# A change to a kernel

A Trainium2 kernel in raw Bass. Each change is traced through the code before it is run; then its result is given, and at the end why.

## The inputs

The reference program's inputs, by name, type and shape:

~~~text
x: float32 [4, 256, 128]
ctx_1024: float32 [4, 1601, 128]
mask_Bx1xSxS2_if1: int32 [4, 1, 256, 1601]
L0_xattn_Wqkv: float32 [384, 128]
L0_xattn_Wout: float32 [128, 128]
L0_xattn_b_out: float32 [128]
L0_xattn_Wgate: float32 [128, 128]
L0_xattn_b_gate: float32 [128]
L0_xattn_gamma: float32 [128]
L0_xattn_beta: float32 [128]
L0_ffn_weight: float32 [128, 128]
L0_ffn_aux_weight1: float32 [128, 128]
L0_ffn_aux_weight2: float32 [128, 128]
L0_ffn_bias: float32 [128]
L1_xattn_wq: float32 [128, 128]
L1_xattn_bq: float32 [128]
L1_xattn_wk: float32 [128, 128]
L1_xattn_bk: float32 [128]
L1_xattn_wv: float32 [128, 128]
L1_xattn_bv: float32 [128]
L1_xattn_wo: float32 [128, 128]
L1_xattn_bo: float32 [128]
L1_ffn_gate_W: float32 [128, 8]
L1_ffn_gate_b: float32 [8]
L1_ffn_expert_W: float32 [8, 128, 128]
L1_ffn_expert_b: float32 [8, 128]
~~~

## The kernel

This version passes the check below. Parts that the changes do not touch are left out, as marked.

~~~python
from contextlib import ExitStack, contextmanager
import concourse.bass as bass
from concourse import mybir
import numpy as np
NB, SQ, SK, D = 4, 256, 1601, 128
H, HD = 16, 8
E = 8
NT = NB * SQ
TS = 124
KT = (SK + TS - 1) // TS
LAST = SK - TS * (KT - 1)
ROWS = SK // KT
SKP = TS * KT
HG = 4
NG = H // HG
BASIS, WIN = 128, 12
# ... lines 17 to 23 left out
RUNS = [(t, min(t + 2, 13)) for t in range(0, 13, 2)]
# ... lines 25 to 27 left out
ACC = 4
# ... lines 29 to 42 left out
def stage(nc, G, carried=()):
    used = list(carried)
    def sem(name):
        used.append(nc.alloc_semaphore(name=f"{name}_again"))
# ... lines 47 to 51 left out
CHUNKS = [(0, 1), (1, 5), (5, 9), (9, KT)]
NC = len(CHUNKS)
CHUNK_KEYS = [(TS * t0, min(TS * t1, SK)) for t0, t1 in CHUNKS]
LOW, HIGH = 6, 7
# ... lines 56 to 67 left out
    def of(self, bank, *what):
        return self.number[(bank, *what)]
KEY_OFFSETS = (0, 3, 5)
def keys_at(j, slot):
# ... lines 72 to 78 stand in the diff
        if slot - at in KEY_OFFSETS[:KEY_STEPS[n]]:
            return b, n, KEY_OFFSETS.index(slot - at)
    return None
def sample_at(j):
    return (35, 37, 39) if j == 0 else (33, 35, 37) if j < NB - 1 else (34, 37, 40)
SPREAD_X_AT = ((0, 14), (0, 17))
# ... lines 85 to 91 stand in the diff
    first = sum(sum(LOOKS[i]) for i in LOOKS if i < j)
    ahead, after = LOOKS.get(j, (0, 0))
    return range(first, first + ahead), range(first + ahead, first + ahead + after)
# ... lines 95 to 104 left out
def main_path(nc, G):
    ps, checks = G["ps"], G["checks"]
    kst, qst, ident, ones_mean = G["k_side"], G["q_side"], G["ident"], G["ones_mean"]
    UB, NJ = KT * NG, 2 * NB
    with ExitStack() as ctx:
        def sb(name, shape, dt=F32):
            return ctx.enter_context(nc.sbuf_tensor(name, shape, dt))
        sems = []
        def sem(name):
            sems.append(nc.alloc_semaphore(name=name))
            return sems[-1]
# ... lines 116 to 123 left out
        oacc = sb("out_sums", [128, 2 * 512])
# ... lines 125 to 169 left out
        TT = SQ // 128
        es, ep, erank, comb = (sb(n, [128, TT, E]) for n in ("gate_scores", "gate_p", "rank", "comb"))
        etop, etot = sb("gate_top", [128, TT]), sb("gate_total", [128, TT])
        ecmp, etie = sb("compare", [128, TT, E, E]), sb("ties", [128, TT, E, E])
        comb_t = sb("comb_t", [E, SQ])
        est, emv, comb_r = sb("e_stats", [128, TT, 6]), sb("e_mean_var", [128, TT, 2]), sb("comb_rstd", [128, TT, E])
        y = sb("y", [128, 2, TT, D])
        side = SideBanks()
        made, seen = ({bank: sem(f"side{bank}_{what}") for bank in (LOW, HIGH)} for what in ("filled", "read"))
        (x_in, xrest_in, xtok_in, xtok_rest_in, w0_in, beta_in, ident_in, wk1_in, q_tab_in, pick_in, q2_in, late_in, expert_in, r_out, r_in, rt_in, tok_all_in,
         v0_out, q0_out, q_in, k1_in, v1_in, shift_in, shift2_in, mask_in, out_sem) = (sem(n) for n in (
            "x_in", "x_rest_in", "x_tok_in", "x_tok_rest_in", "w0_in", "beta_in", "ident_in", "wk1_in", "q_tab_in", "pick_in", "q2_in", "late_in",
            "expert_in", "r_out", "r_in", "rt_in", "tok_all_in", "v0_out", "q0_out", "q_in", "k1_in", "v1_in", "shift_in", "shift2_in", "mask_in", "out_sem"))
# ... lines 183 to 195 left out
        (scores_ready, probs_ready, probs_used, sums_copied, mask_seen, zeroed, den_ready, den_below, den_inside, batch_done,
         all_inside, checked) = (sem(n) for n in (
            "scores_ready", "probs_ready", "probs_used", "sums_copied", "mask_seen", "zeroed", "den_ready", "den_below", "den_inside",
            "batch_done", "all_inside", "checked"))
        (resid, sq_ready, post_pow, o_diff, gated, q1_hi, q1_rest, q1_mid, q1_lo, bz_summed, folds, gate_exp, gate_step,
         expert_sum) = (sem(n) for n in (
# ... lines 202 to 210 stand in the diff
        QL = 16 * len(TERMS)
        N_EXPERT = 5
        GATE_STEPS = 18
        redo_of = {}
        def read_redo(eng):
            eng.wait_ge(lowest_ready, 1)
            return eng.value_load(G["redo"][0:1, 0:1], min_val=0, max_val=1)
# ... lines 218 to 228 left out
        def place_first_queries(eng, part, which):
            rows = [r for r in range(len(TERMS)) if TERMS[r][0] == part]
            for i in which:
                eng.dma_start(qst[rows[i]::HD, query_slot(0), :, :], qp[:, part, columns(0)]).then_inc(q_in, 16)
        def last_values(n):
            return (HIGH, LOW)[KEY_STEPS[n] - 2], n
        def place_far_keys(eng, slot, n):
            k_0, k_1 = ((0, TS), (TS, 5 * TS), (5 * TS, SKP), (0, SKP))[n]
            for i, r in enumerate(FAR):
                eng.dma_start(kst[r::HD, slot, :, k_0:k_1], G["far_k"][i, :, k_0:k_1].unsqueeze(1).broadcast_to((2 * HD, H8, k_1 - k_0)))\
                   .then_inc(far_k_in[n], 16)
        def tensor_program(pe):
# ... lines 241 to 262 left out
            def spread_rstd(bank, n):
                for t in range(*CHUNKS[n]):
                    r = rows_of(t)
                    at = TS * (t - CHUNKS[n][0])
# ... lines 267 to 300 left out
            def keys(b, n, k):
                (t0, t1), (k_0, k_1) = CHUNKS[n], CHUNK_KEYS[n]
                w = k_1 - k_0
                if k == 0:
                    pe.wait_ge(cn_ready, NC * b + n + 1)
                    fill(LOW, "k0", b, n)
                    pe.matmul(ps[:, LOW, 0:w], w0c[:, 2, :], cn[:, k_0:k_1], start=True, stop=True).then_inc(made[LOW], 1)
                    fill(HIGH, "k1", b, n)
                    if b == 0 and n == 0:
                        pe.wait_ge(wk1_in, 16)
                    pe.matmul(ps[:, HIGH, 0:w], wk1[:], ct[:, k_0:k_1], start=True, stop=True).then_inc(made[HIGH], 1)
                else:
                    bank, tiles = (HIGH, LOW)[k - 1], range(t0 + 2 * (k - 1), min(t0 + 2 * k, t1))
                    fill(bank, "v", b, n)
                    for i, t in enumerate(tiles):
                        r = rows_of(t)
                        last = pe.matmul(ps[0:r, bank, 2 * D * i:2 * D * i + 2 * D], ct[:, TS * t:TS * t + r],
                                         wvv.rearrange("p l d -> p (l d)"), start=True, stop=True)
                    last.then_inc(made[bank], 1)
# ... lines 320 to 351 left out
            def scores(u):
# ... lines 353 to 355 left out
                at = slice(TS * t, TS * t + width)
# ... lines 357 to 373 left out
                for i in range(2):
                    for half, bank in enumerate(banks):
                        rows = slice(HALF * half, HALF * half + HALF)
                        last = pe.matmul(ps[0:width, bank, SQ * i:SQ * (i + 1)], kst[rows, j % 2, 2 * g + i, at],
                                         qst[rows, query_slot(j, run), 2 * g + i, :], start=i == 0, stop=True, skip_group_check=True)
                if bias:
                    for half, bank in enumerate(banks):
                        rows = slice(HALF * half, HALF * half + HALF)
                        last = pe.matmul(ps[0:width, bank, :].rearrange("p (i n) -> p i n", n=SQ)[:, :, first_near(run):first_near(run) + NEAR],
                                         G["bias_w"][rows, at], near[rows, t:t + 1, :].broadcast_to((HALF, 2, NEAR)),
                                         start=False, stop=True, skip_group_check=True)
                last.then_inc(scores_ready, 1)
            def values(u):
                j, t, g = u // UB, u % UB // NG, u % NG
# ... lines 388 to 396 left out
                if t == 0 and g % 2 == 0 and j:
                    pe.wait_ge(sums_copied, 2 * (j - 1) + g // 2 + 1)
                for i, h in enumerate(GROUP[g]):
                    last = pe.matmul(ps[32 * i:32 * i + VC, ACC + g // 2, SQ * (g % 2):SQ * (g % 2) + SQ],
                                     v[0:rows, j % 2, t, h, :], p[0:rows, u % 4, SQ * i:SQ * (i + 1)],
                                     start=t == 0 and g % 2 == 0, stop=t == KT - 1, skip_group_check=True)
# ... lines 403 to 408 stand in the diff
                    fill(bank, "pick", j)
                    for g in range(NG):
                        last = pe.matmul(ps[32 * g:32 * g + 32, bank, 0:SQ], G["pick"][:, k, :], oacc[:, g * SQ:(g + 1) * SQ],
# ... lines 412 to 473 left out
            def expert(b, t, banks):
                for i, bank in enumerate(banks):
                    last = pe.matmul(ps[:, bank, :], x[:, b * SQ + 128 * t:b * SQ + 128 * t + 128],
                                     ew[:, 4 * i:4 * i + 4, :].rearrange("p e d -> p (e d)"), start=True, stop=True)
                    last.then_inc(made[bank] if bank in made else last_made, 1)
            def experts(b, k):
# ... lines 480 to 484 left out
                elif k == 1:
# ... lines 486 to 491 left out
                    pe.wait_ge(gw_centred, 1)
# ... lines 493 to 497 left out
                elif k == 2:
                    if b < NB - 1:
                        pe.wait_ge(gate_step, GATE_STEPS * b + 17)
                    else:
                        pe.wait_ge(comb_ready, 1)
# ... lines 503 to 506 left out
                elif k == 3:
                    pe.wait_ge(seen[HIGH], side.of(HIGH, "comb", b))
# ... lines 509 to 567 left out
            spread_rstd(ACC, 2).then_inc(r_spread, 1)
# ... lines 569 to 576 left out
            spread_rstd(ACC + 1, 3).then_inc(r_spread, 1)
# ... lines 578 to 600 left out
        def sync_program(sp):
# ... lines 602 to 607 left out
            def store_rstd(b):
                sp.wait_ge(rs_ready, b + NC)
                sp.dma_start(G["r_dram"][b].rearrange("(p t) -> p t", t=KT), rs_row[:]).then_inc(r_out, 16)
            def load_rstd(b):
                sp.wait_ge(r_out, 16 * b)
                sp.wait_ge(made[LOW], side.of(LOW, "k0", b - 1, NC - 1))
                sp.dma_start(cn[:], G["r_dram"][b:b + 1, 0:SK].broadcast_to((128, SK))).then_inc(r_in, 16)
# ... lines 615 to 619 left out
            def place_keys(b, n, which=(0, 1, 2)):
                c, s = NC * b + n, n % 2
                k_0, k_1 = CHUNK_KEYS[n]
                if n == 0 and b > 1:
                    sp.wait_ge(scores_ready, UB * (b - 1))
                for part in which:
                    sp.wait_ge((hi0, mid0, lo0)[part], c + 1)
                    for r in range(len(TERMS)):
                        if TERMS[r][1] == part:
                            sp.dma_start(kst[r::HD, b % 2, :, k_0:k_1], kp0[:, s, part, 0:k_1 - k_0]).then_inc(k_in[n], 16)
            def load_queries_of(j):
# ... lines 631 to 634 left out
                if j > 1:
                    sp.wait_ge(scores_ready, UB * (j - 1))
# ... lines 637 to 646 left out
            def place_far(j, run):
                slot, which = query_slot(j, run), run if j < NB else len(RUNS)
                if run > 1:
                    sp.wait_ge(scores_ready, UB * j + NG * RUNS[run - 2][1])
# ... lines 651 to 662 left out
            def load_second_values(j):
# ... lines 664 to 668 left out
                sp.wait_ge(probs_used, UB * (j - 1))
# ... lines 670 to 678 left out
                    sp.dma_start(qst[row:row + 1, query_slot(j, run), :, :], shift[H8 * half:H8 * half + H8, :]).then_inc(done, 16)
            def store_output(b):
# ... lines 681 to 690 stand in the diff
                k_0, k_1 = CHUNK_KEYS[n]
                sp.dma_start(k_table[:, 2 * k_0:2 * k_1], G["k_table"][:, 2 * k_0:2 * k_1]).then_inc(table_in[n], 16)
# ... lines 693 to 707 left out
            place_keys(0, 0)
# ... lines 709 to 715 left out
            place_keys(0, 1)
# ... lines 717 to 719 left out
            place_keys(0, 2)
            store_rstd(1)
            place_far(0, 3)
            load_rstd_tiles(1)
            load_rstd(1)
            place_keys(0, 3)
# ... lines 726 to 730 left out
            place_keys(1, 0)
            place_keys(1, 1)
# ... lines 733 to 742 stand in the diff
                place_far(j, 2)
                load_queries_of(j + 1)
                place_far(j + 1, 0)
                place_keys(j + 1, 0)
# ... lines 747 to 763 stand in the diff
                    load_second_keys(j + 1, range(0, 3))
                    load_queries_of(j + 1)
# ... lines 766 to 782 left out
                        sp.dma_start(dst[:], src).then_inc(expert_in, 16)
                if j > NB:
# ... lines 785 to 795 stand in the diff
                    pool.wait_ge(mask_seen, i)
                b, (c, k_0, k_1) = i // 4, MASK_PIECES[i % 4]
# ... lines 798 to 838 left out
            def post_power(k):
                if k < 2 * NB:
                    pool.wait_ge(seen[HIGH], side.of(HIGH, "var", k))
                else:
                    pool.wait_ge(e_var, k - 2 * NB + 1)
# ... lines 844 to 850 left out
            def rank_last():
                S4 = (128, TT, E, E)
                pool.wait_ge(rank_step, 1)
                pool.tensor_tensor(etie[:], etie[:], lower[:].unsqueeze(1).broadcast_to(S4), ALU.mult).then_inc(rank_step, 1)
# ... lines 855 to 866 stand in the diff
                pool.memset(v[:, slot].rearrange("p t h c -> p (t h c)"), 1.0).then_inc(values_set, 1)
            def high_parts(n):
# ... lines 869 to 914 left out
            for b in range(1, NB):
                for n in range(NC):
                    norm_context(b, n)
                if b == 2:
                    look_at_mask(0)
# ... lines 920 to 931 stand in the diff
                    for k in range(2):
                        post_power(2 * (b - 2) + k)
            query_parts(1)
            for j in range(NB - 1, NJ - 1):
# ... lines 936 to 943 left out
                        if i + 1 < 4 * NB:
                            look_at_mask(i + 1)
# ... lines 946 to 953 stand in the diff
                act.wait_ge(scores_ready, u + 1)
                if u >= 4:
                    act.wait_ge(probs_used, u - 3)
# ... lines 957 to 982 left out
            def middle_of_second(b, n):
# ... lines 984 to 986 left out
                act.activation(kp1[:, s, 1, 0:w], k1[:, s, 0:w], ACT.Copy).then_inc(mid1, 1)
            def high_of_first(n):
                w = CHUNK_KEYS[n][1] - CHUNK_KEYS[n][0]
                act.wait_ge(k0_full, n + 1)
                act.activation(kp0[:, n, 0, 0:w], ka[:, n, 0:w], ACT.Copy).then_inc(hi0, 1)
            def middle_of_first(n):
                w = CHUNK_KEYS[n][1] - CHUNK_KEYS[n][0]
                act.wait_ge(rest0, n + 1)
                act.activation(kp0[:, n, 1, 0:w], ka[:, n, 0:w], ACT.Copy).then_inc(mid0, 1)
            def high_queries(k):
                cols = slice(0, SQ) if k == 0 else slice(SQ, NT)
                act.wait_ge(q_full, (1, 3)[k])
                act.activation(qp[:, 0, cols], q[:, cols], ACT.Copy).then_inc(q_hi, 1)
            def middle_queries(k):
                cols = slice(0, SQ) if k == 0 else slice(SQ, NT)
                act.wait_ge(q_rest, k + 1)
                act.activation(qp[:, 1, cols], q[:, cols], ACT.Copy).then_inc(q_mid, 1)
# ... lines 1004 to 1048 left out
            act.activation(w0c[:, 0:4, :].rearrange("p i d -> p (i d)"), ps[:, LOW, :], ACT.Copy).then_inc(seen[LOW], 1)
# ... lines 1050 to 1069 left out
            for u in range(NJ * UB):
                exp(u)
                j, i = u // UB, u % UB
                load_bulk(j, i)
                for lag, part in ((2, second_keys), (6, middle_of_second)):
                    key = keys_at(*divmod(u - lag, UB))
# ... lines 1076 to 1080 left out
                    middle_queries(1)
                if gate_at(j, i - 3) in (0, 4):
# ... lines 1083 to 1092 stand in the diff
            redo_of["ACT"] = read_redo(act)
        def vector_program(dve):
# ... lines 1095 to 1194 left out
            def copy_turned_rstd(b):
                dve.wait_ge(made[HIGH], side.of(HIGH, "rstd", b))
                dve.tensor_copy(rs[0:TS, b % 2, :], ps[0:TS, HIGH, 0:KT]).then_inc(seen[HIGH], 1)
                dve.wait_ge(seen[HIGH], side.of(HIGH, "rstd", b))
            def rotate_keys(b, n):
                c, s = NC * b + n, n % 2
                k_0, k_1 = CHUNK_KEYS[n]
                w = k_1 - k_0
                dve.wait_ge(table_in[n], 16)
                if c >= 2:
                    dve.wait_ge(lo0, max(c - 1, 2))
                dve.wait_ge(made[LOW], side.of(LOW, "k0", b, n))
                dve.scalar_tensor_tensor(out=ka[:, s, 0:w], in0=ps[:, LOW, 0:w], scalar=beta_cols[:, 2:3], in1=k_table[:, 2 * k_0:2 * k_0 + w],
                                         op0=ALU.add, op1=ALU.mult)
                if c:
                    dve.wait_ge(k0_full, c)
                for to in range(0, 128, 32):
                    at = to ^ 32
                    last = dve.scalar_tensor_tensor(out=kb[to:to + 32, 0:w], in0=ps[at:at + 32, LOW, 0:w], scalar=beta_cols[at:at + 32, 2:3],
                                                    in1=k_table[at:at + 32, 2 * k_0 + w:2 * k_1], op0=ALU.add, op1=ALU.mult)
                last.then_inc(seen[LOW], 1)
            def high_part(b, n):
                c, s = NC * b + n, n % 2
                w = CHUNK_KEYS[n][1] - CHUNK_KEYS[n][0]
                b2, n2 = chunk_before(b, n, 2)
                dve.wait_ge(k_in[n2], QL * (b2 + 1))
                dve.wait_ge(k0_out[s], 16 * (c // 2))
                dve.wait_ge(k0_full, c + 1)
                dve.tensor_copy(kp0[:, s, 0, 0:w], ka[:, s, 0:w]).then_inc(hi0, 1)
            def middle_part(b, n):
                c, s = NC * b + n, n % 2
                w = CHUNK_KEYS[n][1] - CHUNK_KEYS[n][0]
                dve.wait_ge(rest0, c + 1)
                dve.tensor_copy(kp0[:, s, 1, 0:w], ka[:, s, 0:w]).then_inc(mid0, 1)
            def both_values(b, n, k):
                c, s = NC * b + n, n % 2
                t0, t1 = CHUNKS[n]
                if k == 0:
                    if c >= 2:
                        dve.wait_ge(v1_out[s], 16 * (c // 2))
                    else:
                        dve.wait_ge(values_set, 2)
                    if n == 0 and b == 1:
                        dve.wait_ge(values_set, 3)
                    if n == 0 and b > 1:
                        dve.wait_ge(probs_used, UB * (b - 1))
                        dve.wait_ge(v0_out, 16 * (b - 1))
                bank, a0, a1 = (HIGH, LOW)[k], t0 + 2 * k, min(t0 + 2 * k + 2, t1)
                if a1 == KT and a1 - a0 > 1:
                    pieces = ((a0, a1 - 1), (a1 - 1, a1))
                else:
                    pieces = ((a0, a1),)
                dve.wait_ge(made[bank], side.of(bank, "v", b, n))
                for p0, p1 in pieces:
                    r, nt = rows_of(p1 - 1), p1 - p0
                    at = 2 * D * (p0 - a0)
                    both = ps[0:r, bank, at:at + 2 * D * nt].rearrange("p (t l h d) -> p t l h d", l=2, h=H, d=HD)
                    dve.tensor_tensor(v[0:r, b % 2, p0:p1, :, 0:HD], both[:, :, 0],
                                      rs[0:r, b % 2, p0:p1].unsqueeze(2).unsqueeze(3).broadcast_to((r, nt, H, HD)), ALU.mult)
                    last = dve.tensor_copy(v1s[0:r, s, p0 - t0:p1 - t0, :, 0:HD], both[:, :, 1])
                last.then_inc(seen[bank], 1)
            def keys(b, n):
                rotate_keys(b, n)
                both_values(b, n, 0)
                high_part(b, n)
                if KEY_STEPS[n] > 2:
                    both_values(b, n, 1)
                middle_part(b, n)
            def look_at_mask(i):
                _, k_0, k_1 = MASK_PIECES[i % 4]
                dve.wait_ge(mask_in, 16 * (i + 1))
                at = 2 * NB + i
                dve.tensor_reduce(checks[:, at:at + 1], mask_q[:, 0:k_1 - k_0], AX.X, ALU.min, apply_absolute_value=True)\
                   .then_inc(mask_seen, 1)
            def sample_maxima(j, c):
                for half_, bank in enumerate((2 * c, 2 * c + 1) if j == 0 else (LOW, HIGH)):
# ... lines 1271 to 1282 left out
            def copy_sums(j):
                if j:
# ... lines 1285 to 1291 stand in the diff
                dve.wait_ge(made[LOW], side.of(LOW, "pick", j))
                dve.wait_ge(den_ready, j + 1)
# ... lines 1294 to 1297 left out
            def check_sums(j):
                check_range(j)
                check_finite(j)
# ... lines 1301 to 1377 left out
            def token_norm(b):
                dve.wait_ge(made[HIGH], side.of(HIGH, "xt", b))
                for t in range(TT):
                    dve.bn_stats(est[:, t, :], ps[:, HIGH, 128 * t:128 * t + 128]).then_inc(e_stats, 1)
                dve.wait_ge(e_stats, TT * (b + 1))
                for t in range(TT):
                    dve.bn_aggr(emv[:, t, :], est[:, t, :]).then_inc(e_aggr, 1)
                dve.wait_ge(e_aggr, TT * (b + 1))
                dve.tensor_scalar(prs[:], emv[:, :, 1], EPS, None, ALU.add).then_inc(e_var, 1)
                if b > 1:
                    dve.wait_ge(out_sem, 16 * TT * (b - 1))
                dve.tensor_copy(y[:, b % 2], ps[:, HIGH, 0:SQ].rearrange("p (t d) -> p t d", d=D)).then_inc(seen[HIGH], 1)
            def centre_experts():
# ... lines 1391 to 1397 left out
                dve.sem_inc(gw_centred, 1)
            def choose(b):
                def bc(a, shape):
                    return a.broadcast_to(shape)
                first = GATE_STEPS * b
# ... lines 1403 to 1411 left out
                dve.wait_ge(gate_step, first + 1)
                dve.tensor_reduce(etop[:], es[:], AX.X, ALU.max).then_inc(gate_step, 1)
                dve.wait_ge(gate_step, first + 2)
# ... lines 1415 to 1417 left out
                dve.wait_ge(gate_step, first + 4)
                dve.reciprocal(etot[:], etot[:]).then_inc(gate_step, 1)
                dve.wait_ge(gate_step, first + 5)
                dve.tensor_tensor(ep[:], ep[:], bc(etot[:].unsqueeze(2), S3), ALU.mult).then_inc(gate_step, 1)
                dve.wait_ge(gate_step, first + 6)
# ... lines 1423 to 1425 left out
                dve.wait_ge(gate_step, first + 8)
                dve.tensor_tensor(etie[:], etie[:], bc(lower[:].unsqueeze(1), S4), ALU.mult).then_inc(gate_step, 1)
                dve.wait_ge(gate_step, first + 9)
                dve.tensor_tensor(ecmp[:], ecmp[:], etie[:], ALU.add).then_inc(gate_step, 1)
                dve.wait_ge(gate_step, first + 10)
                dve.tensor_reduce(erank[:], ecmp[:], AX.X, ALU.add).then_inc(gate_step, 1)
                dve.wait_ge(gate_step, first + 11)
                dve.tensor_scalar(erank[:], erank[:], 2.0, None, ALU.is_lt).then_inc(gate_step, 1)
                dve.wait_ge(gate_step, first + 12)
                dve.scalar_tensor_tensor(out=comb[:], in0=ep[:], scalar=0.1, in1=erank[:], op0=ALU.max, op1=ALU.mult)\
                   .then_inc(gate_step, 1)
                dve.wait_ge(gate_step, first + 13)
                dve.tensor_reduce(etot[:], comb[:], AX.X, ALU.add).then_inc(gate_step, 1)
                dve.wait_ge(gate_step, first + 14)
                dve.reciprocal(etot[:], etot[:]).then_inc(gate_step, 1)
                dve.wait_ge(gate_step, first + 15)
                dve.tensor_scalar(etot[:], etot[:], 0.5, None, ALU.mult).then_inc(gate_step, 1)
                dve.wait_ge(gate_step, first + 16)
                dve.tensor_tensor(comb[:], comb[:], bc(etot[:].unsqueeze(2), S3), ALU.mult).then_inc(gate_step, 1)
                dve.wait_ge(gate_step, first + 17)
                dve.tensor_tensor(comb_r[:], comb[:], bc(prs[:].unsqueeze(2), S3), ALU.mult).then_inc(gate_step, 1)
                dve.wait_ge(made[HIGH], side.of(HIGH, "comb", b))
                dve.tensor_copy(comb_t[:], ps[0:E, HIGH, 0:SQ]).then_inc(seen[HIGH], 1)
            def choose_last():
# ... lines 1450 to 1452 left out
                first = GATE_STEPS * b
# ... lines 1454 to 1461 left out
                dve.wait_ge(gate_step, first + 1)
                dve.tensor_reduce(etop[:], es[:], AX.X, ALU.max).then_inc(gate_step, 1)
                dve.wait_ge(gate_step, first + 2)
                dve.tensor_tensor(comb[:], es[:], bc(etop[:].unsqueeze(2), S3), ALU.subtract).then_inc(gate_step, 1)
                dve.wait_ge(gate_step, first + 3)
                dve.tensor_scalar(es[:], comb[:], -87.0, None, ALU.max).then_inc(gate_step, 1)
                dve.wait_ge(gate_step, first + 4)
                other, own = bc(es[:].unsqueeze(2), (128, TT, E, E)), bc(es[:].unsqueeze(3), (128, TT, E, E))
                dve.tensor_tensor(etie[:], other, own, ALU.is_equal).then_inc(rank_step, 1)
                dve.tensor_tensor(ecmp[:], other, own, ALU.is_gt).then_inc(rank_step, 1)
                dve.tensor_scalar(half_prs[:], prs[:], 0.5, None, ALU.mult).then_inc(prs_halved, 1)
# ... lines 1473 to 1475 left out
                dve.tensor_reduce(etot[:], ep[:], AX.X, ALU.add).then_inc(last_step, 1)
                dve.wait_ge(seen[HIGH], side.of(HIGH, "least"))
                dve.tensor_scalar(G["redo"][:], lowest[:], 0.5, None, ALU.is_lt).then_inc(lowest_ready, 1)
                dve.wait_ge(last_step, 1)
                dve.reciprocal(etot[:], etot[:]).then_inc(last_step, 1)
                dve.wait_ge(last_step, 2)
                dve.tensor_tensor(ep[:], ep[:], bc(etot[:].unsqueeze(2), S3), ALU.mult).then_inc(last_step, 1)
                dve.wait_ge(last_step, 3)
                dve.tensor_scalar(ep[:], ep[:], 0.1, None, ALU.max).then_inc(last_step, 1)
                dve.wait_ge(rank_step, 4)
                dve.tensor_reduce(erank[:], ecmp[:], AX.X, ALU.add).then_inc(last_step, 1)
                dve.wait_ge(last_step, 5)
                dve.scalar_tensor_tensor(out=comb[:], in0=erank[:], scalar=2.0, in1=ep[:], op0=ALU.is_lt, op1=ALU.mult).then_inc(last_step, 1)
                dve.wait_ge(last_step, 6)
                dve.tensor_reduce(etot[:], comb[:], AX.X, ALU.add).then_inc(last_step, 1)
                dve.wait_ge(last_step, 7)
                dve.reciprocal(etot[:], etot[:]).then_inc(last_step, 1)
                dve.wait_ge(last_step, 8)
                dve.wait_ge(prs_halved, 1)
# ... lines 1495 to 1499 left out
                last.then_inc(comb_ready, 1)
# ... lines 1501 to 1508 left out
            def weigh(b):
                out = y[:, b % 2]
                add_bias(b)
                for t in range(TT):
                    for e in range(E):
                        bank, i = (LOW, HIGH)[e // 4], e % 4
                        if i == 0:
                            dve.wait_ge(made[bank], side.of(bank, "expert", b, t))
                        add = dve.scalar_tensor_tensor(out=out[:, t, :], in0=ps[:, bank, D * i:D * i + D], scalar=comb_r[:, t, e:e + 1],
                                                       in1=out[:, t, :], op0=ALU.mult, op1=ALU.add)
                        if i == 3:
                            add.then_inc(seen[bank], 1)
                            dve.wait_ge(seen[bank], side.of(bank, "expert", b, t))
# ... lines 1522 to 1524 left out
            def weigh_last():
# ... lines 1526 to 1528 left out
                for e in range(E):
                    dve.wait_ge(last_made, 1 + e // 4)
                    dve.scalar_tensor_tensor(out=out[:, 0, :], in0=ps[:, e // 4, D * (e % 4):D * (e % 4) + D], scalar=comb_r[:, 0, e:e + 1],
# ... lines 1532 to 1541 stand in the diff
                dve.wait_ge(mask_seen, 4 * NB)
                dve.tensor_reduce(least[:], checks[:], AX.X, ALU.min).then_inc(least_ready, 1)
# ... lines 1544 to 1561 left out
            rotate_keys(0, 0)
# ... lines 1563 to 1578 left out
            for k in range(2):
                both_values(0, 1, k)
            norm_context(3)
            rotate_keys(0, 2)
            x_deviations(2, XT)
            both_values(0, 2, 0)
            high_part(0, 2)
            both_values(0, 2, 1)
            middle_part(0, 2)
            row_deviations(1)
            keys(0, 3)
# ... lines 1590 to 1594 left out
            copy_turned_rstd(1)
            low_queries(1)
            keys(1, 0)
            keys(1, 1)
            norm_x(1)
            for c in range(2):
                sample_maxima(1, c)
# ... lines 1602 to 1617 stand in the diff
                if j + 2 < NB:
                    row_deviations(j + 2)
                keys(j + 1, 2)
                keys(j + 1, 3)
# ... lines 1622 to 1629 left out
            for j in range(NB - 1, NJ):
# ... lines 1631 to 1633 left out
                check_sums(j - 1)
# ... lines 1635 to 1645 left out
                if j < NJ - 1:
# ... lines 1647 to 1655 left out
            take_sums(NJ - 1)
            check_range(NJ - 1)
            project(NB - 1)
            check_finite(NJ - 1)
# ... lines 1660 to 1663 left out
            redo_of["DVE"] = read_redo(dve)
        tensor_program(nc.tensor)
        sync_program(nc.sync)
# ... lines 1667 to 1673 stand in the diff
def load_keys(eng, G, layer, b, slot, done, terms=range(len(TERMS))):
    kd = G["k_dram"][layer, b].rearrange("(i h) s k -> i s h k", h=H8)
    for n in terms:
        eng.dma_start(G["k_side"][n::HD, slot, :, 0:SK], kd[:, TERMS[n][1]]).then_inc(done, 16)
def layer_norm_x(nc, G, tag, src, dst):
    ps, ones_mean = G["ps"], G["ones_mean"]
    HALF, PER = NT // 2, NT // 256
    with ExitStack() as ctx:
        sq = ctx.enter_context(nc.sbuf_tensor(f"ln_sq_{tag}", [128, NT], F32))
        rstd = ctx.enter_context(nc.sbuf_tensor(f"ln_rstd_{tag}", [128, 2 * PER], F32))
        sems = [G["sem"](f"{n}_{tag}") for n in
                ("ln_mean", "ln_centred", "ln_squared", "ln_var", "ln_dev", "ln_rstd", "ln_spread", "ln_normed")]
        mean, centred, squared, var, dev, rstd_ready, spread, normed = sems
# ... lines 1687 to 1753 left out
def queries_again(nc, G, xn):
    ps = G["ps"]
    with ExitStack() as ctx:
        q = ctx.enter_context(nc.sbuf_tensor("q_full_redo", [128, NT], F32))
        qp = ctx.enter_context(nc.sbuf_tensor("q_parts_redo", [128, 3, NT], BF16))
        q_ready, q_full, hi, rest, mid, lo, stored = (G["sem"](n) for n in (
# ... lines 1760 to 1764 left out
        def _(sp):
            for n in range(2):
                sp.wait_ge(lo, n + 1)
                sp.dma_start(G["q_dram"][1, :, :, half(n)], qp[:, :, half(n)]).then_inc(stored, 16)
            sp.wait_ge(stored, 32)
# ... lines 1770 to 1774 left out
        def _(act):
            for part, ready, done in ((0, q_full, hi), (1, rest, mid)):
                for n in range(2):
                    act.wait_ge(ready, n + 1)
                    act.activation(qp[:, part, half(n)], q[:, half(n)], ACT.Copy).then_inc(done, 1)
# ... lines 1780 to 1791 left out
def attention_full_maximum(nc, G, layer, att):
    ps = G["ps"]
    bias = layer == 0
    with ExitStack() as ctx:
        def sb(name, shape, dt=F32):
            return ctx.enter_context(nc.sbuf_tensor(f"{name}_redo{layer}", shape, dt))
# ... lines 1798 to 1806 left out
        oacc = sb("out_sums", [128, 2 * 512])
# ... lines 1808 to 1863 left out
        def _(pool):
# ... lines 1865 to 1867 left out
            with pool.Fori(0, NB) as b:
                with pool.Fori(0, KT // 2) as i:
                    for s in range(2):
                        pool.wait_ge(v_in, 32 * (b + 1))
                        pool.wait_ge(probs_used, NG * KT * b + NG)
# ... lines 1873 to 2085 left out
    ps = G["ps"]
# ... lines 2087 to 2134 left out
    ps = G["ps"]
# ... lines 2136 to 2167 left out
    ps = G["ps"]
# ... lines 2169 to 2186 left out
def experts(nc, G, x, xn, ew):
    ps = G["ps"]
    TT = NT // 128
    with ExitStack() as ctx:
        def sb(name, shape, dt=F32):
            return ctx.enter_context(nc.sbuf_tensor(f"{name}_again", shape, dt))
# ... lines 2193 to 2202 left out
        comb = sb("comb", [128, TT, E])
        comb_t = sb("comb_t", [E, NT])
        y = sb("y", [128, TT, 128])
        weighted_y = sb("weighted_y", [128, 2, E + 1, D])
        gs_ps, ct_ps, ct_sb, yp, base_summed, base_ready, weighted, biased, done, out_sem = (sem(n) for n in (
# ... lines 2208 to 2214 left out
        def _(sp):
            for t in range(TT):
                sp.wait_ge(done, t + 1)
                sp.dma_start(G["out"][128 * t:128 * t + 128], y[:, t, :]).then_inc(out_sem, 16)
            sp.wait_ge(out_sem, 16 * TT)
        @block.tensor
        def _(pe):
# ... lines 2222 to 2238 left out
            for t in range(TT):
# ... lines 2240 to 2244 left out
                pe.matmul(base_ps, comb_t[:, 128 * t:128 * t + 128], eb[:], start=False, stop=True).then_inc(base_summed, 1)
        @block.scalar
        def _(act):
            act.wait_ge(step, 3)
            act.activation(pr[:], s[:], ACT.Exp).then_inc(exp_ready, 1)
            for t in range(TT):
# ... lines 2251 to 2253 left out
                act.activation(weighted_y[:, t % 2, E, :], ps[:, 3 * (1 - t % 2), 0:D], ACT.Copy).then_inc(base_ready, 1)
        @block.vector
        def _(dve):
# ... lines 2257 to 2290 left out
            dve.tensor_reduce(tot[:], comb[:], AX.X, ALU.add).then_inc(exp_ready, 1)
# ... lines 2292 to 2296 left out
            dve.tensor_tensor(comb[:], comb[:], bc(tot[:].unsqueeze(2), S3), ALU.mult).then_inc(step, 1)
            dve.wait_ge(ct_ps, 1)
            dve.tensor_copy(comb_t[:], ps[0:E, 1:3, :].rearrange("p a n -> p (a n)")).then_inc(ct_sb, 1)
            def weigh(t):
# ... lines 2301 to 2304 left out
                dve.tensor_tensor(weighted_y[:, k, 0:E, :], ps[:, 4 + 2 * k:6 + 2 * k, :].rearrange("p a (e d) -> p (a e) d", d=D),
                                  bc(comb[:, t, :].unsqueeze(2), (128, E, D)), ALU.mult).then_inc(weighted, 1)
# ... lines 2307 to 2320 left out
def all_again(nc, G):
    with ExitStack() as ctx:
        def sb(name, shape, dt=F32):
            return ctx.enter_context(nc.sbuf_tensor(f"{name}_again", shape, dt))
# ... lines 2325 to 2353 left out
def program(nc, G):
    with ExitStack() as ctx:
        def sb(name, shape, dt=F32):
            return ctx.enter_context(nc.sbuf_tensor(name, shape, dt))
        G["ps"] = ctx.enter_context(nc.psum_tensor("ps", [128, 8, 512], F32))
# ... lines 2359 to 2362 left out
        G["checks"] = sb("checks", [128, 6 * NB])
        G["redo"] = sb("redo", [1, 1], I32)
# ... lines 2365 to 2378 stand in the diff
    return np.arange(D).reshape(2, H8, HD).transpose(0, 2, 1).reshape(D)
def group_order():
    return (np.array(GROUP).reshape(H)[:, None] * HD + np.arange(HD)).reshape(D)
def first_near(run):
    first = int((TS * RUNS[run][0] + 0.5) * BASIS / SK - 0.5)
    return min(2 * first + 1, SQ - NEAR) if run else 0
def shape_constants():
# ... lines 2386 to 2393 left out
    def resize(n):
        at = (np.arange(n) + 0.5) * BASIS / n - 0.5
        w = np.maximum(0.0, 1.0 - np.abs(at[:, None] - np.arange(BASIS)[None, :]))
# ... lines 2397 to 2432 left out
        side = np.where(q < n0, -1.0, np.where(q >= n0 + NEAR, 1.0, 0.0))
# ... lines 2434 to 2485 left out
def lay_out(v):
    side, group = side_order(), group_order()
# ... lines 2488 to 2492 left out
    first = np.zeros((128, KT, D), ctx.dtype)
# ... lines 2494 to 2519 left out
    G = {k: nc.dram_tensor(f"in_{k}", a.shape, mybir.dt.from_np(a.dtype), kind="ExternalInput").ap()
         for k, a in arrays.items()}
    for k in ("bias_q", "bias_k", "near_q", "far_q", "far_k"):
        G[k] = G[k].bitcast(BF16)
# ... lines 2524 to 2531 left out
~~~

## The check

Each version is built for the chip and then run in the instruction-level simulator with its race detector on. The run must end, and the outputs must be finite and agree with the reference within bounds. A version can fail by a data race, a semaphore race, a deadlock, NaN or inf, wrong values, a read of memory that it has not written, or a refusal by the build. The simulator fills memory that was never written with NaN and refuses most reads of bytes that still belong to an earlier tile.

## Change 1, to the kernel above

~~~diff
--- before.py
+++ after.py
@@ -72,7 +72,7 @@
     if j == 0:
         first = {2: (0, 2), 8: (0, 3), 24: (1, 0), 28: (1, 1), 40: (1, 2), 46: (1, 3)}
     elif j < NB - 1:
-        first = {at: (j + 1, n) for n, at in enumerate((7, 11, 18, 25))}
+        first = {at: (j + 1, n) for n, at in enumerate((10, 14, 20, 26) if j == 1 else (7, 11, 18, 25))}
     else:
         return None
     for at, (b, n) in first.items():
@@ -85,7 +85,7 @@
 QUERIES_AT = ((0, 15), (0, 18))
 TURN_RSTD_AT = {(0, 22): 1, (1, 6): 2, (2, 6): 3}
 CENTRE_X_AT = ((0, 20), (0, 34))
-FOLD_AT = ((1, 4), (1, 5))
+FOLD_AT = ((1, 8), (1, 9))
 PICK_AT = 3
 LOOKS = {1: (0, 1), 2: (0, 1), NB - 1: (1, 2), NB: (1, 3), NB + 1: (1, 3), NB + 2: (1, 2)}
 def looks_of(j):
@@ -202,9 +202,9 @@
             "residual", "post_squared", "post_pow", "o_diff", "gated", "q1_hi", "q1_rest", "q1_mid", "q1_lo", "bz_summed", "folds",
             "gate_exp", "gate_step", "expert_sum"))
         first_made, first_seen = sem("first_sample"), sem("first_maxima")
-        (e_stats, e_aggr, e_var, gw_centred, last_made, last_scaled, last_sum, last_added, last_step, rank_step, prs_halved, comb_ready,
+        (e_stats, e_aggr, e_var, gw_centred, last_made, last_scaled, last_copied, last_sum, last_added, last_step, rank_step, prs_halved, comb_ready,
          comb_r_ready) = (sem(n) for n in (
-            "e_stats", "e_aggr", "e_var", "gate_w_centred", "last_made", "last_scaled", "last_sum", "last_added", "last_step", "rank_step",
+            "e_stats", "e_aggr", "e_var", "gate_w_centred", "last_made", "last_scaled", "last_copied", "last_sum", "last_added", "last_step", "rank_step",
             "prs_halved", "comb_ready", "comb_r_ready"))
         y_done = [sem(f"y_done{t}") for t in range(TT)]
         least_ready, lowest_ready = sem("least_ready"), sem("lowest_ready")
@@ -403,6 +403,8 @@
                 last.then_inc(probs_used, 1)
             def pick(j):
                 pe.wait_ge(sums_copied, 2 * j + 2)
+                if j == NJ - 1:
+                    pe.wait_ge(last_copied, 1)
                 if j == 0:
                     pe.wait_ge(pick_in, 16)
                 for k, bank in ((1, HIGH), (0, LOW)):
@@ -681,10 +683,7 @@
                 if b:
                     sp.wait_ge(out_sem, 16 * TT * b)
                 for t in range(TT):
-                    if b < NB - 1:
-                        sp.wait_ge(seen[HIGH], side.of(HIGH, "expert", b, t))
-                    else:
-                        sp.wait_ge(y_done[t], 1)
+                    sp.wait_ge(seen[HIGH], side.of(HIGH, "expert", b, t))
                     at = b * SQ + 128 * t
                     sp.dma_start(G["out"][at:at + 128], y[:, b % 2, t, :]).then_inc(out_sem, 16)
             def load_tables(n):
@@ -733,10 +732,10 @@
             place_far(0, 6)
             load_shift(1)
             load_second_copy(1)
+            store_rstd(2)
             sp.dma_start(G["q_dram"][0], qp[:]).then_inc(q0_out, 16)
-            store_rstd(2)
+            place_keys(1, 2)
             load_rstd_tiles(2)
-            place_keys(1, 2)
             load_rstd(2)
             place_keys(1, 3)
             for j in range(1, NB - 1):
@@ -747,17 +746,18 @@
                 place_far(j, 3)
                 place_keys(j + 1, 1)
                 place_far(j, 4)
+                if j + 2 < NB:
+                    store_rstd(j + 2)
                 place_keys(j + 1, 2)
                 if j + 2 < NB:
-                    store_rstd(j + 2)
                     load_rstd_tiles(j + 2)
                 place_far(j, 5)
                 place_keys(j + 1, 3)
+                if j + 2 < NB:
+                    load_rstd(j + 2)
                 place_far(j, 6)
                 load_shift(j + 1)
                 load_second_copy(j + 1)
-                if j + 2 < NB:
-                    load_rstd(j + 2)
             for j in range(NB - 1, NJ - 1):
                 if j == NB - 1:
                     place_far(j, 2)
@@ -785,11 +785,18 @@
                     store_output(j - NB - 1)
                 load_shift(j + 1)
             store_output(NB - 2)
-            store_output(NB - 1)
-            sp.wait_ge(out_sem, 16 * TT * NB)
             for s in range(2):
                 sp.wait_ge(k0_out[s], 16 * NB * NC // 2)
             redo_of["SP"] = read_redo(sp)
+        def stored(sp):
+            sp.wait_ge(out_sem, 16 * TT * (NB - 1))
+        def store_last(sp):
+            stored(sp)
+            for t in range(TT):
+                at = (NB - 1) * SQ + 128 * t
+                sp.wait_ge(y_done[t], 1)
+                sp.dma_start(G["out"][at:at + 128], y[:, (NB - 1) % 2, t, :]).then_inc(out_sem, 16)
+            sp.wait_ge(out_sem, 16 * TT * NB)
         def gpsimd_program(pool):
             def look_at_mask(i):
                 if i:
@@ -855,12 +862,14 @@
                 pool.wait_ge(rank_step, 3)
                 pool.tensor_tensor(ecmp[:], ecmp[:], etie[:], ALU.add).then_inc(rank_step, 1)
             def add_last():
-                for e in range(1, E):
-                    pool.wait_ge(last_scaled, e + 1)
-                    if e > 1:
-                        pool.wait_ge(last_added, e - 1)
-                    pool.tensor_tensor(p[:, 0, 0:D], p[:, 0, 0:D], p[:, 0, D * e:D * e + D], ALU.add).then_inc(last_added, 1)
-                pool.wait_ge(last_added, E - 1)
+                for i, (at, n) in enumerate(((0, 2 * D), (2 * D, 2 * D))):
+                    pool.wait_ge(last_scaled, 4 * i + 4)
+                    pool.tensor_tensor(p[:, 0, at:at + n], p[:, 0, at:at + n], p[:, 0, at + 4 * D:at + 4 * D + n], ALU.add)\
+                        .then_inc(last_added, 1)
+                for i, n in enumerate((2 * D, D)):
+                    pool.wait_ge(last_added, 2 + i)
+                    pool.tensor_tensor(p[:, 0, 0:n], p[:, 0, 0:n], p[:, 0, n:2 * n], ALU.add).then_inc(last_added, 1)
+                pool.wait_ge(last_added, 4)
                 pool.wait_ge(seen[LOW], side.of(LOW, "base", NB - 1))
                 pool.tensor_tensor(y[:, (NB - 1) % 2, 1, :], y[:, (NB - 1) % 2, 1, :], p[:, 0, 0:D], ALU.add).then_inc(y_done[1], 1)
             def ones_of_values(slot):
@@ -920,12 +929,12 @@
                 for n in range(NC):
                     parts(b, n)
                     store_keys(b, n)
-                    if b == 1 and n == 1:
+                    if b == 1 and n == 2:
                         pool.wait_ge(seen[LOW], side.of(LOW, "xn", 1))
                         pool.tensor_tensor(x[:], x[:], xn[:], ALU.add).then_inc(plus, 1)
                     if b == NB - 1 and n == 1:
                         query_parts(0)
-                    if b + 1 < NB and n == 2:
+                    if b + 1 < NB and n == 1:
                         power_of_rows(b + 1)
                 if b > 1:
                     look_at_mask(b - 1)
@@ -946,8 +955,8 @@
             post_power(3 * NB - 2)
             post_power(3 * NB - 1)
             rank_last()
+            redo_of["POOL"] = read_redo(pool)
             add_last()
-            redo_of["POOL"] = read_redo(pool)
         def scalar_program(act):
             def exp(u):
                 rows = rows_of(u % UB // NG)
@@ -1083,10 +1092,15 @@
                     gate(j - 1, gate_at(j, i - 3))
                 if expert_at(j, i - 7) == 1:
                     gate_exps(j - 5)
+            act.wait_ge(probs_used, UB * NJ)
+            act.activation(oacc[:, 512 + SQ:1024], ps[:, ACC + 1, SQ:512], ACT.Copy).then_inc(last_copied, 1)
             act.wait_ge(gate_step, GATE_STEPS * (NB - 1) + 3)
             act.activation(ep[:], comb[:], ACT.Exp).then_inc(gate_exp, 1)
             act.wait_ge(comb_r_ready, 1)
-            for e in range(E):
+            for i, e in enumerate((0, 1, 4, 5, 2, 3, 6, 7)):
+                if i == 2:
+                    act.wait_ge(made[HIGH], side.of(HIGH, "comb", NB - 1))
+                    act.activation(comb_t[:], ps[0:E, HIGH, 0:SQ], ACT.Copy).then_inc(seen[HIGH], 1)
                 act.wait_ge(last_made, 2 * (TT - 1) + 1 + e // 4)
                 act.activation(p[:, 0, D * e:D * e + D], ps[:, 2 * (TT - 1) + e // 4, D * (e % 4):D * (e % 4) + D], ACT.Copy,
                                scale=comb_r[:, TT - 1, e:e + 1]).then_inc(last_scaled, 1)
@@ -1285,7 +1299,8 @@
                     dve.wait_ge(made[HIGH], side.of(HIGH, "pick", j - 1))
                 for n in range(2):
                     dve.wait_ge(probs_used, UB * (j + 1) - 2 + 2 * n)
-                    dve.tensor_copy(oacc[:, 512 * n:512 * n + 512], ps[:, ACC + n, :]).then_inc(sums_copied, 1)
+                    w = SQ if j == NJ - 1 and n else 512
+                    dve.tensor_copy(oacc[:, 512 * n:512 * n + w], ps[:, ACC + n, 0:w]).then_inc(sums_copied, 1)
             def take_sums(j):
                 dve.wait_ge(made[HIGH], side.of(HIGH, "pick", j))
                 dve.reciprocal(inv[:], ps[:, HIGH, 0:SQ]).then_inc(den_ready, 1)
@@ -1532,10 +1547,7 @@
                                              in1=out[:, 0, :], op0=ALU.mult, op1=ALU.add).then_inc(y_done[0] if e == E - 1 else last_sum, 1)
                     if e < E - 1:
                         dve.wait_ge(last_sum, e + 1)
-                    if e == 0:
-                        dve.wait_ge(made[HIGH], side.of(HIGH, "comb", b))
-                        dve.tensor_copy(comb_t[:], ps[0:E, HIGH, 0:SQ]).then_inc(seen[HIGH], 1)
-                    if e == 3:
+                    if e == 4:
                         add_bias(b)
             def least_of_checks():
                 dve.wait_ge(checked, NJ)
@@ -1602,16 +1614,23 @@
             make_shift(1)
             row_deviations(2)
             keys(1, 2)
-            keys(1, 3)
+            rotate_keys(1, 3)
+            both_values(1, 3, 0)
             copy_sums(0)
+            both_values(1, 3, 1)
+            high_part(1, 3)
+            middle_part(1, 3)
             for j in range(1, NB - 1):
                 take_sums(j - 1)
+                copy_turned_rstd(j + 1)
                 if j == 1:
                     for k in range(2):
                         fold_weights(k)
-                copy_turned_rstd(j + 1)
-                check_sums(j - 1)
+                else:
+                    check_sums(j - 1)
                 keys(j + 1, 0)
+                if j == 1:
+                    check_sums(j - 1)
                 keys(j + 1, 1)
                 if j > 1:
                     query_parts(j - 2)
@@ -1667,7 +1686,7 @@
         gpsimd_program(nc.gpsimd)
         scalar_program(nc.scalar)
         vector_program(nc.vector)
-    return sems, redo_of
+    return sems, redo_of, stored, store_last
 def fill_sides(nc, G, pool, filled):
     pool.memset(G["k_side"][:].rearrange("p s h k -> p (s h k)").bitcast(F32), BF16_ONES).then_inc(filled, 1)
     pool.memset(G["q_side"][:].rearrange("p s h n -> p (s h n)").bitcast(F32), 0.0).then_inc(filled, 1)
@@ -2365,14 +2384,18 @@
         G["centre_ident"], G["pick"] = sb("centre_ident", [128, 2, 128]), sb("pick", [128, 2, HG * HD])
         G["ident"] = G["centre_ident"][:, 1, :]
         G["beta_cols"] = sb("beta_products", [128, 5])
-        sems, redo_of = main_path(nc, G)
+        sems, redo_of, stored, store_last = main_path(nc, G)
         for name, eng in (("PE", nc.tensor), ("ACT", nc.scalar), ("POOL", nc.gpsimd), ("DVE", nc.vector), ("SP", nc.sync)):
-            eng.br_lt(redo_of[name], 1, on_true="all_done", on_false="all_again")
+            eng.br_lt(redo_of[name], 1, on_true="last_stores", on_false="all_again")
         with nc.body("all_again"):
+            stored(nc.sync)
             nc.all_engine_barrier()
             nc.clear_and_free_semaphores(sems)
             nc.all_engine_barrier()
             all_again(nc, G)
+            nc.br("all_done")
+        with nc.body("last_stores"):
+            store_last(nc.sync)
             nc.br("all_done")
         nc.switch_bb("all_done")
 def side_order():
~~~

### Trace

1. Hunks in order.
   - `keys_at`: for j == 1 the starts become 10, 14, 20, 26 (banks LOW, HIGH).
   - `FOLD_AT`: (1,8), (1,9).
   - New semaphore `last_copied`; `pick(NJ-1)` waits for it.
   - `store_output` loses its `y_done` branch.
   - SP: `store_rstd`, `load_rstd_tiles`, `load_rstd` and `place_keys` are reordered. `store_output(NB-1)` is replaced by `stored`/`store_last`.
   - Pool: `add_last` becomes a tree over `p`; the `plus` add moves to n == 2 and `power_of_rows` to n == 1; `read_redo` comes before `add_last`.
   - ACT: a new copy of half of bank ACC+1 into `oacc`, a new copy of HIGH into `comb_t`, a new order of e.
   - DVE: the last `copy_sums` narrows to `w = SQ`; `comb_t` is removed; `add_bias` runs after e = 4; keys(1,3), check and fold are reordered.
   - `program`: new body `last_stores`.

2. Do the new key positions collide with other side-bank work? With offsets 0, 3, 5 the trips for j = 1 are 10, 13; 14, 17, 19; 20, 23, 25; 26, 29, 31. Pick is at 3, the turned rstd at 6, folds at 8 and 9, and samples at 33, 35, 37. No index repeats. DVE at j = 1 runs `take_sums(0)`, `copy_turned_rstd(2)`, `fold_weights`, `keys(2, 0)`, which is the same order. Closed for the printed consumers.

3. Can the split of keys(1,3) on DVE lock with PE? PE emits the parts of (1,3) at i = 46, 49, 51. `copy_sums(0)` waits for `probs_used` 50 and 52 before `both_values(1, 3, 1)` frees LOW. A fill needing that LOW read before values(51) would make a cycle. The next side fill among the printed positions is `PICK_AT = 3` in j = 1. It follows `pe.wait_ge(sums_copied, 2 * j + 2)`, so values(51) must precede it on PE. No cycle is shown. Delaying `high_part(1, 3)` delays `hi0` = 8 and what waits for it; the keys of chunk 3 are first used from tile 9 of j = 1.

4. Does moving `power_of_rows` make Pool and SP wait on each other? The hunk starts at line 920, inside the body of `for b in range(1, NB)`, so b is 1, 2, 3. At b = 1, `power_of_rows(2)` follows parts(1,1). DVE runs `row_deviations(2)` before `keys(1, 2)`, after keys(1,1). SP then runs `store_rstd(2)` (`rs_ready` 2 + 4 = 6) before `place_keys(1, 2)`. Pool needs nothing from place_keys(1,2) to get there.
   At b = 2, DVE runs `row_deviations(3)` after keys(2,1) and before keys(2,2); SP runs `store_rstd(3)` after place_keys(2,1). Closed in both trips, as far as the printed lines go.

5. Is `cn` overwritten too early by the earlier `load_rstd(3)`? It keeps `sp.wait_ge(made[LOW], side.of(LOW, "k0", b - 1, NC - 1))`, here k0 of (2,3), the last read of the old `cn`. `r_out` 48 needs three stores, and store 3 precedes it on SP. Closed.

6. Does the tree in `add_last` use finished products? ACT writes e = 0, 1, 4, 5, then 2, 3, 6, 7. Pool waits for `last_scaled` 4 and adds columns 4D:6D (e 4, 5) to 0:2D (e 0, 1). It waits for 8 and adds 6D:8D to 2D:4D. After `last_added` 2 it adds 2D:4D to 0:2D, after 3 it adds D:2D to 0:D, and after 4 it adds into y. Every expert enters once, and each dependent add waits. The operands are SBUF, legal for Pool. Closed by `pool.wait_ge(last_added, 2 + i)`.

7. Is `comb_t` on ACT ordered? It waits for `made[HIGH]` of comb NB-1. The earlier base matmul reading `comb_t` stands before that transpose on PE, whose matmuls complete in program order. Base then waits for `seen[HIGH]` of comb in `experts` k == 3. ACT first needs `last_made` 4 for e = 4, 5; the PE line issuing those experts is left out. The bias follows on DVE after `last_sum` 5, and Pool waits for `seen[LOW]` of base. No fault is shown.

8. The narrowed last sums. DVE has `dve.wait_ge(probs_used, UB * (j + 1) - 2 + 2 * n)`. With UB = 52 and NJ = 8, n = 0 waits for 414 and copies bank ACC; n = 1 waits for 416 and reads `ps[:, ACC + n, 0:w]`, that is bank 5, columns 0:256, 128 partitions. ACT has `act.wait_ge(probs_used, UB * NJ)`, also 416, then reads `ps[:, ACC + 1, SQ:512]`, bank 5, columns 256:512, on the same 128 partitions.

9. Are the destinations and the older reader safe? DVE writes `oacc` 512:768 and ACT writes 768:1024, which are disjoint. PE's pick(6) read `oacc` at the start of j = 7, before values 416 on the in-order PE, so ACT's wait covers it. Pick(7) waits for both `sums_copied` 16 and `last_copied` 1. The values are complete. Whether hidden DVE checks read `oacc` cannot be seen.

10. Does anything order the two reads of bank 5? DVE's n = 1 copy waits only for `probs_used`, then increments `sums_copied`, which ACT does not wait for. ACT increments `last_copied`, which only PE waits for. Both start on the same increment, the 416th. Disjoint columns do not help: the Trainium skill's page "PSUM — Partial Sum Buffer" says that two engines on one bank and quadrant at once collide, ScalarE read with VectorE read included, at disjoint columns too, and that colliding readers mostly get wrong data. All four quadrants are shared. The suspicion stands as an unordered bank conflict. By address alone the accesses do not overlap, so only a detector that counts reads against reads by bank reports it.

11. Output and exit. `store_output(b)` now serves b up to 2. `stored` waits for 16·2·3 = 96, `store_last` waits for each `y_done`, and the final wait is 128. On the redo side `stored` finishes the earlier stores, then a barrier precedes the clearing. The last `y_done` increments lack an explicit waiter there; whether the barrier drains the engines is builder behaviour, left open. Pool's early `read_redo` waits for `lowest_ready`, which DVE raises without needing `add_last`. No cycle.

12. Weighing. Schedules, counts and the tree close on the printed lines. The remaining fault is DVE and ACT reading bank 5 together with no semaphore between them, released by one increment on every run. It ranks first, above the possible clear of `y_done`. The forecast is a PSUM bank conflict; the doubt is whether the check counts two reads.

Verdict before the run: it fails with a data race (chance of passing: 45 in 100).

### Result

The version failed with a data race.

~~~text
PsumBankConflict: PSUM bank conflict (core 0): Activation READ(ps) and the earlier DVE READ(ps) both use PSUM bank 5, partitions 0-31, and nothing orders them: the earlier instruction is DVE instruction #668 and engine Activation is only synchronized with DVE instructions through #658.
Prior Instruction I-9413 : DVE TensorCopy wait:S[probs_used]>=416 out=[dt.float32@out_sums_set+512:[[1024, 128], [1, 256]]] in=[dt.float32@ps_set+2560:[[4096, 128], [1, 256]]]  update:S[sums_copied]++1
Current Instruction I-8072 : ACT Activation wait:S[probs_used]>=416 out=[dt.float32@out_sums_set+768:[[1024, 128], [1, 256]]] in=[dt.float32@ps_set+2816:[[4096, 128], [1, 256]], 0, 1, 0] func=ActivationFunctionType.Copy  update:S[last_copied]++1
~~~

## Trying a fix

Step 10 found it: ACT I-8072 and DVE I-9413 both wait only for probs_used 416 and read bank 5; ACT knows DVE through #658, not #668. ACT must also wait for sums_copied 2 * NJ = 16, which needs no new semaphore and keeps both half copies.

~~~diff
--- before.py
+++ after.py
@@ -1094,4 +1094,5 @@
                     gate_exps(j - 5)
             act.wait_ge(probs_used, UB * NJ)
+            act.wait_ge(sums_copied, 2 * NJ)
             act.activation(oacc[:, 512 + SQ:1024], ps[:, ACC + 1, SQ:512], ACT.Copy).then_inc(last_copied, 1)
             act.wait_ge(gate_step, GATE_STEPS * (NB - 1) + 3)
~~~

The sixteenth sums_copied increment is attached to I-9413, so ACT reads bank 5 only after DVE has finished. The DVE copy does not need last_copied, and pick(NJ - 1) already waits for both counts, so no cycle shows. A second fault may still be hidden in the later ACT copy into comb_t, the reordered stores or the new exit body, where lines are left out; the printed ones close. Chance of passing: 80 in 100.

The patched version passed the check.

The run confirms that ordering ACT's read behind DVE's closes the bank 5 conflict; it was not run on a chip. The patch cures the fault, but gives up the overlap of the two half copies. Making DVE wait for `last_copied` before its last copy would order them too. The pass does not prove each reordering alone.

## Why change 1 failed

Two engines may not access one PSUM bank and quadrant at once, so something must order their accesses, reads and disjoint columns included. The rule comes from the message and from the Trainium skill's PSUM page. Before the change, DVE alone copied the whole bank in one instruction, so there was no ACT copy for it to meet. A chip would be harmed whenever the reads overlap: the page measured `PSUM_COLLISION` and mostly wrong data for a ScalarE read with a VectorE read.

The trace in hindsight. The forecast before the first run was right. Step 10 decided it, resting on both waits found in step 8. The result settles step 12's doubt: the checker does report two reads of one bank at disjoint columns. Steps 2, 3, 4 and 7 rest partly on lines left out, as several of them say, and step 11 leaves open whether the barrier covers the last `y_done` increments. The patched version keeps `store_last` and that redo path, so it has the same open point; which branch the check took is not shown.

To carry over. When a PSUM copy is split between ScalarE and VectorE, check that the halves lie in different banks or quadrants or that a semaphore orders them; disjoint columns and read-only access do not suffice.
